# A change to a kernel

A Trainium2 kernel in raw Bass. Each change is traced through the code before it is run; then its result is given, and at the end why.

## The inputs

From the reference program:

~~~python
kernel_name = 'mk_xattn_ffn_d1_seqx_r2_5c1a54'
~~~

The reference program's inputs, by name, type and shape:

~~~text
x: float32 [2, 1024, 2048]
ctx_4096: float32 [2, 2048, 2048]
L0_xattn_x1_scale: float32 [1]
L0_xattn_x1_zp: float32 [1]
L0_xattn_x2_scale: float32 [1]
L0_xattn_x2_zp: float32 [1]
L0_ffn_w_gate: float32 [1024, 2048]
L0_ffn_s_wgate: float32 [1024]
L0_ffn_w_up: float32 [1024, 2048]
L0_ffn_s_wup: float32 [1024]
L0_ffn_w_down: float32 [2048, 1024]
L0_ffn_s_wdown: float32 [2048]
L0_ffn_inv_gate: float32 [2048]
L0_ffn_inv_up: float32 [2048]
L0_ffn_inv_inter: float32 [1024]
~~~

## The kernel

This version passes the check below. Parts that the changes do not touch are left out, as marked.

~~~python
import concourse.bass as bass
from concourse import mybir
from contextlib import ExitStack
EPS = 1e-5
QUANT_FLOOR = 1e-8
INV_QMAX = 1.0 / 127.0
LIMIT = 10.0
CENTRE = 128.0
EXPONENT = 0x7F800000
def build(nc, x, ctx_in, s1_in, z1_in, s2_in, z2_in, w_gate, sw_gate, w_up, sw_up, w_down, sw_down,
          inv_gate, inv_up, inv_inter, out):
    fp32, fp16, bf16 = mybir.dt.float32, mybir.dt.float16, mybir.dt.bfloat16
# ... lines 13 to 15 left out
    B, M, D = x.shape
    I = w_gate.shape[0]
    P = 128
    NT = B * M // P
    TB = NT // B
    KT = D // P
    KI = I // P
    CW = 512
    NCH = D // CW
    BLK = 4
    G1 = NT * NCH
    XR = 6
    CS = 5
    QUADS = B * NCH * 4
    LASTROW = NT // BLK * NCH - 1
# ... lines 31 to 33 left out
    x2_d = nc.dram_tensor("x2_scratch", (NT * P, D), fp32).ap()
    qi_d = nc.dram_tensor("qi_scratch", (NT * P, I), fp16).ap()
    rs_d = nc.dram_tensor("row_scales", (2 * I + D,), fp32).ap()
    with ExitStack() as stack:
        base = (nc.sbuf_base + 63) // 64 * 64
        KB = 1024
        def at(name, kb, shape, dt):
            return nc.alloc_sbuf_tensor_at(name, shape, dt, offset=base + int(kb * KB))
        def sem(name):
            return stack.enter_context(nc.semaphore(name))
        slots_c = at("ctx_slots", 0, [P, 8, KT, CW], fp16)
        slots_w = at("gate_up_slots", 0, [P, 8, KT, 2, CW // 2], fp16)
        slots_d = at("down_slots", 0, [P, 8, KI, 2, CW], fp16)
        X = at("x_tiles", 80, [P, XR, D], fp32)
        Z = 128
        cst = at("ctx_stage", Z, [P, 2, 4, CW], fp32)
        cst_more = [at("ctx_stage2", Z + 16, [P, 4, CW], fp32), at("ctx_stage3", 64, [P, 4, CW], fp32),
                    at("ctx_stage4", 72, [P, 4, CW], fp32)]
        wst = [at("w_stage0", Z + 16, [P, D], fp32), at("w_stage1", Z, [P, D], fp32)]
        whi = [at("w_hi0", Z + 24, [P, D], fp16), at("w_hi1", Z + 8, [P, D], fp16)]
        wlo = [at("w_lo0", Z + 12, [P, D], fp16), at("w_lo1", Z + 36, [P, D], fp16)]
# ... lines 55 to 61 stand in the diff
        swgu_b = at("gate_up_scales_b", Z, [P, 4, CW], fp32)
        gu = at("gate_and_up", Z + 8, [P, 2, CW], fp32)
        invi_b = at("inv_inter_b", Z + 12, [P, I], fp32)
        inter = at("inter_bf16", Z + 24, [P, I], bf16)
        qi8 = at("qi_i8", Z + 24, [P, I], i8)
        qi16 = at("qi_f16", Z + 26, [P, I], fp16)
        QT = [at("qT_even", Z + 28, [P, 2, KT, P], fp16), at("qT_odd", Z + 16, [P, 2, KT, P], fp16)]
        invu_b = at("inv_up_b", Z + 36, [P, D], fp32)
        invg_b = at("inv_gate_b", Z + 44, [P, D], fp32)
        bufB = at("xsu", Z + 52, [P, D], fp32)
        q8 = at("q_i8", Z + 60, [P, D], i8)
        bufA = at("x2_then_xsg", Z + 62, [P, D], fp32)
        hb = at("h_bf16", Z + 70, [P, D], bf16)
        q16 = at("q_f16", Z + 74, [P, D], fp16)
        tmp = at("down_tmp", Z, [P, 4, CW], fp32)
        qiT = at("qiT", Z + 36, [P, XR, KI, P], fp16)
        swd_b = at("down_scale_b", Z + 52, [P, NCH, CW], fp32)
        dst = [at("d_stage0", Z + 62, [P, I], fp32), at("d_stage1", Z + 70, [P, I], fp32)]
        dhi = [at("d_hi0", Z + 66, [P, I], fp16), at("d_hi1", Z + 74, [P, I], fp16)]
        dlo = [at("d_lo0", Z + 68, [P, I], fp16), at("d_lo1", Z + 76, [P, I], fp16)]
        djunk = [at("d_abs_junk0", Z + 66, [P, I], bf16), at("d_abs_junk1", Z + 74, [P, I], bf16)]
        ones = at("ones", Z + 78, [P, P], fp16)
        smalls = at("small_operands", Z + 78.25, [P, 384], fp32)
        assert base + (Z + 79.75) * KB <= nc.sbuf_usable_end
# ... lines 86 to 97 left out
        qp = small(4)
# ... lines 99 to 102 left out
        sw = small(2 * KI + KT)
# ... lines 104 to 108 left out
        ps = stack.enter_context(nc.psum_tensor("ps", [P, 8, CW], fp32))
        params_in, sw_in, setup = sem("params_in"), sem("sw_in"), sem("setup")
# ... lines 111 to 113 left out
        q1t_ready = [sem(f"q1t_ready{i}") for i in range(BLK)]
        x2_stored = [sem(f"x2_stored{i}") for i in range(BLK)]
        c_loaded = [sem(f"c_loaded{i}") for i in range(5)]
        c_quant, c_cast = sem("c_quant"), sem("c_cast")
        acc_step, acc_ready, colsum_done, colbias_ready = sem("acc_step"), sem("acc_ready"), sem("colsum_done"), sem("colbias_ready")
        pe_done, evac_done, xadj_done = sem("pe_done"), sem("evac_done"), sem("xadj_done")
        pool_chain, stats_ready = sem("pool_chain"), sem("stats_ready")
        w_loaded = [sem("w_loaded0"), sem("w_loaded1")]
        hi_moved = [sem("hi_moved0"), sem("hi_moved1")]
        lo_moved = [sem("lo_moved0"), sem("lo_moved1")]
        swa_ready = sem("swa_ready")
        wsum_ready, wsc_step, wsc_ready = sem("wsum_ready"), sem("wsc_step"), sem("wsc_ready")
        hi_ready, lo_ready = sem("hi_ready"), sem("lo_ready")
# ... lines 127 to 131 left out
        xs_ready = [sem("xsg_ready"), sem("xsu_ready")]
        q8_ready = [sem("qg8_ready"), sem("qu8_ready")]
        q16_ready = [sem("qg16_ready"), sem("qu16_ready")]
        qT_ready = [[sem(f"q{n}T_ready{s}") for s in range(2)] for n in "gu"]
        q_step, silu_ready, ev_step = sem("q_step"), sem("silu_ready"), sem("ev_step")
        qi8_ready, qi16_ready, qi_stored = sem("qi8_ready"), sem("qi16_ready"), sem("qi_stored")
        qiT_ready = [sem(f"qiT_ready{s}") for s in range(XR)]
        x2r_loaded = [sem(f"x2r_loaded{s}") for s in range(XR)]
# ... lines 140 to 146 stand in the diff
        chunk_of = [c + NCH * (m // TB) for m, c in groups]
# ... lines 148 to 164 stand in the diff
        jobs_until = [max(n for n, job in enumerate(jobs) if job[0] == k) + 1 for k in range(8)]
        NJ = 2 * KI
        def w_rows(n):
            part, t = jobs[n]
            if part >= 4:
                return w_down[((part - 4) * 4 + t) * P:((part - 4) * 4 + t + 1) * P, :]
# ... lines 171 to 177 stand in the diff
        FIRST = XR * NCH
        groups3 = [(g % XR, g // XR) for g in range(FIRST)]
        def halves(ap):
            return ap.rearrange("p (a b) -> p a b", a=2)
# ... lines 182 to 191 left out
        def _(sp):
            def load_x(m):
                if m >= XR:
                    sp.wait_ge(x2_stored[(m - XR) % BLK], 16 * ((m - XR) // BLK + 1))
                sp.dma_start(X[:, m % XR, :], x_f[m * P:(m + 1) * P, :]).then_inc(x_loaded[m % XR], 16)
            def transpose_x(m):
# ... lines 198 to 234 stand in the diff
                    sp.wait_ge(pe_done, free_at[slot])
                    if slot >= 5:
                        for m in ((10, 11) if slot == 7 else range(NT - BLK, NT)):
                            sp.wait_ge(x2_stored[m % BLK], 16 * (m // BLK + 1))
                    cols = slice(t % 2 * P, (t % 2 + 1) * P)
                    to = [slots_w[:, slot, :, hl, cols] for hl in range(2)]
                    hi, lo = whi[n % 2], wlo[LO_OF[n]]
                else:
                    slot = D_SLOT[k - 4]
# ... lines 244 to 255 stand in the diff
                sp.wait_ge(c_cast, QUADS)
                sp.wait_ge(x2_stored[0], 16)
                sp.dma_start(bufA[:, :], x2_d[0:P, :]).then_inc(x2_loaded, 16)
                sp.wait_ge(pe_done, last_group[11] + 1)
                sp.dma_start(invg_b[:, :], inv_gate.partition_broadcast(P)).then_inc(invg_in, 16)
            def load_invu_first():
                sp.wait_ge(xadj_done, G1)
                sp.dma_start(bufB[:, :], inv_up.partition_broadcast(P)).then_inc(invu_first, 16)
            def transpose_q(which, t, s):
# ... lines 265 to 269 left out
                sp.dma_start_transpose(QT[s][:, which, :, :], q16[:, :]).then_inc(qT_ready[which][s], 16)
            def load_x2(t):
                wait_apart(sp, q8_ready[0], t)
                sp.dma_start(bufA[:, :], x2_d[ds(t * P, P), :]).then_inc(x2_loaded, 16)
            def store_qi(t):
                wait_apart(sp, qi16_ready, t + 1)
# ... lines 276 to 296 stand in the diff
                move_w(n)
            transpose_q(0, 1, 1)
            for b in range(2):
                sp.wait_ge(lo_moved[b], 16 * KI)
            sp.dma_start(invu_b[:, :], inv_up.partition_broadcast(P)).then_inc(invu_in, 16)
            sp.dma_start(invi_b[:, :], inv_inter.partition_broadcast(P)).then_inc(invi_in, 16)
            load_x2(2)
            transpose_q(1, 1, 1)
            def position2(t, s):
                store_qi(t - 1)
                transpose_q(0, t + 1, 1 - s)
                if not isinstance(t, int) or t + 2 < NT:
                    load_x2(t + 2)
                transpose_q(1, t + 1, 1 - s)
            with sp.Fori(0, NT // 2 - 2) as p:
                position2(p * 2 + 1, 1)
# ... lines 313 to 320 stand in the diff
            def slot3(t):
                return t if t < XR else (t - XR) % 5
            def fetch_qi(t):
# ... lines 324 to 328 left out
            def store_out(t):
                q = slot3(t)
                sp.wait_ge(res_ready, FIRST - XR + t + 1 if t < XR else t * NCH + NCH)
                sp.dma_start(out_f[t * P:(t + 1) * P, :], X[:, q, :]).then_inc(out_stored[q], 16)
            sp.wait_ge(xs_ready[1], NT)
# ... lines 334 to 336 left out
            for n in range(NJ + 4, NJ + 7):
                move_w(n)
# ... lines 339 to 341 left out
            move_w(NJ + 7)
            for t in range(3, XR):
                fetch_x2(t)
            for n in range(NJ + 8, NJ + 10):
                move_w(n)
# ... lines 347 to 360 left out
        def _(act):
            act.preload_act_table(ACT.Silu)
            def load_quad(q):
                j, kq = q // 4, q % 4
                if before[q] is not None:
                    act.wait_ge(c_quant, before[q] + 1)
                act.dma_start(stages[stage_of[q]],
                              ctx_f[j // NCH, :, 4 * kq:4 * kq + 4, (j % NCH) * CW:(j % NCH + 1) * CW])\
                   .then_inc(c_loaded[stage_of[q]], 16)
            def cast_quad(q):
                j, kq = q // 4, q % 4
                act.wait_ge(c_quant, q + 1)
                for new in range(QUADS):
                    if before[new] == q:
                        load_quad(new)
                if j >= CS:
# ... lines 377 to 382 stand in the diff
                act.wait_ge(ln_ready, m + 1)
                act.wait_ge(x_loaded[m % XR], 16 * (m // XR + 1))
                if m >= 1:
                    act.wait_ge(xq_ready, m)
# ... lines 387 to 395 stand in the diff
                if j >= CS:
# ... lines 397 to 402 stand in the diff
                act.wait_ge(w_loaded[b], 16 * (n // 2 + 1))
                if n >= 2 and n not in (NJ, NJ + 1):
                    act.wait_ge(hi_moved[b], 16 * (n // 2))
                nc.scalar.activation(junk[:, :], stage[:, :], ACT.Abs, accum_out=wsum[:, b:b + 1]).then_inc(wsum_ready, 1)
            def split_hi(n):
                b = n % 2
                stage, hi = (wst[b], whi[b]) if n < NJ else (dst[b], dhi[b])
                act.wait_ge(wsc_ready, n + 1)
                nc.scalar.activation(hi[:, :], stage[:, :], ACT.Identity, bias=0.0,
                                     scale=wsc[:, b:b + 1]).then_inc(hi_ready, 1)
            def split_next(n):
# ... lines 414 to 419 stand in the diff
                    act.wait_ge(xs_ready[1], t)
                act.wait_ge(x2_loaded, t * 16 + 16)
                nc.scalar.activation(hb[:, :], bufA[:, :], ACT.Identity, bias=b2[:, s:s + 1],
                                     scale=a2[:, s:s + 1]).then_inc(hb_ready, 1)
            def cast_q(which, t, count, s):
                act.wait_ge(q8_ready[which], t + 1)
                if which == 1:
                    act.wait_ge(qT_ready[0][s], count)
                elif not isinstance(t, int) or t >= 1:
# ... lines 429 to 437 stand in the diff
                if g in colsum_at:
# ... lines 439 to 454 stand in the diff
            split_next(P1_JOBS + 2)
            cast_q(0, 1, 16, 1)
            for n in range(P1_JOBS + 3, NJ - 1):
                split_next(n)
            split_hi(NJ - 1)
            def silu(t, half):
                act.wait_ge(evac_done, t * 4 + (G1 + 2 * half + 1))
                nc.scalar.activation(gu[:, 0, :], gu[:, 0, :], ACT.Silu).then_inc(silu_ready, 1)
            def cast_qi(t):
# ... lines 464 to 466 left out
                nc.scalar.activation(qi16[:, :], qi8[:, :], ACT.Copy).then_inc(qi16_ready, 1)
# ... lines 468 to 479 left out
            cast_qi(0)
            position(1, 1, True, 16)
            with act.Fori(1, NT // 2 - 1) as p:
# ... lines 483 to 488 stand in the diff
            for n in range(NJ + 1, NJ + 6):
                split_next(n)
            silu(NT - 1, 1)
            split_next(NJ + 6)
            cast_qi(NT - 1)
            for n in range(NJ + 7, len(jobs)):
                split_next(n)
        @block.gpsimd
        def _(pool):
            steps = [0]
            def link(ins):
# ... lines 500 to 513 stand in the diff
                    pool.wait_ge(rs_stored, 16 * k)
                pool.dma_start(rs_d[k * CW:(k + 1) * CW].rearrange("(t p) -> p t", p=P), swa[:, 4 * k:4 * k + 4],
                               allow_slow_non_contiguous=True).then_inc(rs_stored, 16)
            def spread_scales(k):
                pool.wait_ge(rs_stored, 16 * (k + 1))
                if k < 4:
                    pool.wait_ge(lo_ready, NJ)
                    to = swgu_b[:, k, :]
                else:
                    pool.wait_ge(q8_ready[1], NT)
                    to = swd_b[:, k - 4, :]
                pool.dma_start(to, rs_d[k * CW:(k + 1) * CW].partition_broadcast(P)).then_inc(sw_b_in[k], 16)
# ... lines 526 to 535 left out
            def adjust(g):
                (m, c), j = groups[g], chunk_of[g]
# ... lines 538 to 543 left out
                pool.wait_ge(colbias_ready, j + 1)
                part = X[:, m % XR, c * CW:(c + 1) * CW]
                nc.gpsimd.tensor_tensor(part, part, colb[:, j % CS, :], ALU.add).then_inc(xadj_done, 1)
            pool.wait_ge(scalars_ready, 1)
            for m in range(BLK):
# ... lines 549 to 554 stand in the diff
            link(nc.gpsimd.tensor_scalar(ptmp[:, :], mv2[:, 1:2], EPS, None, ALU.add))
            link(nc.gpsimd.tensor_tensor(a2[:, 0:1], ptmp[:, :], nhalf[:, :], ALU.pow))
            pool.wait_ge(ln_ready, NT)
# ... lines 558 to 562 left out
            nc.gpsimd.tensor_tensor(bufA[:, :], hb[:, :], invg_b[:, :], ALU.mult).then_inc(xs_ready[0], 1)
            pool.wait_ge(invu_first, 16)
            nc.gpsimd.tensor_tensor(bufB[:, :], hb[:, :], bufB[:, :], ALU.mult).then_inc(xs_ready[1], 1)
            chain0 = steps[0]
            def smooth(t, s, between=None):
                first = (t - 1) * 3 + chain0
# ... lines 569 to 571 left out
                pool.wait_ge(pool_chain, first + 1)
                nc.gpsimd.tensor_tensor(a2[:, s:s + 1], ptmp, nhalf, ALU.pow).then_inc(pool_chain, 1)
                wait_apart(pool, pool_chain, first + 2)
                nc.gpsimd.tensor_scalar(pneg, a2[:, s:s + 1], -1.0, None, ALU.mult).then_inc(pool_chain, 1)
                wait_apart(pool, pool_chain, first + 3)
# ... lines 577 to 579 left out
                nc.gpsimd.tensor_tensor(bufA[:, :], hb[:, :], invg_b[:, :], ALU.mult).then_inc(xs_ready[0], 1)
                if between is not None:
                    between()
                pool.wait_ge(q8_ready[1], t)
                nc.gpsimd.tensor_tensor(bufB[:, :], hb[:, :], invu_b[:, :], ALU.mult).then_inc(xs_ready[1], 1)
# ... lines 585 to 594 left out
            def residual(g, q, c, buf, count):
                pool.wait_ge(evac_done, g + (2 * G1 + 1))
                pool.wait_ge(x2r_loaded[q], count)
                part = X[:, q, c * CW:(c + 1) * CW]
                nc.gpsimd.tensor_tensor(part, part, tmp[:, buf, :], ALU.add).then_inc(res_ready, 1)
# ... lines 600 to 613 left out
        def _(dve):
# ... lines 615 to 619 left out
            dve.wait_ge(params_in, 64)
# ... lines 621 to 630 left out
            def quant_quad(q):
                dve.wait_ge(c_loaded[stage_of[q]], quad_in(q))
                if q >= 1:
                    dve.wait_ge(c_cast, q)
                nc.vector.tensor_scalar(cu8[:, :, :], stages[stage_of[q]], is2[:, 0:1], qp[:, 3:4],
                                        ALU.mult, ALU.add).then_inc(c_quant, 1)
            def col_add(q):
                j, kq = q // 4, q % 4
                if kq == 0:
                    return
                dve.wait_ge(c_cast, q + 1)
                part = slots_c[:, j % CS, 4 * kq:4 * kq + 4, :]
                if kq == 1:
                    if j >= 1:
                        dve.wait_ge(colsum_done, j)
                    ins = nc.vector.tensor_tensor(acc[:, :, :], slots_c[:, j % CS, 0:4, :], part, ALU.add)
                else:
                    dve.wait_ge(acc_step, 2 * j + kq - 1)
                    ins = nc.vector.tensor_tensor(acc[:, :, :], acc[:, :, :], part, ALU.add)
                ins.then_inc(acc_ready if kq == 3 else acc_step, 1)
# ... lines 651 to 658 left out
            def ln1_stats(m):
                dve.wait_ge(x_loaded[m % XR], 16 * (m // XR + 1))
                row_stats(X[:, m % XR, :], mv1[:, 2 * m:2 * m + 2], m)
            def evacuate(g):
# ... lines 663 to 665 left out
                part = X[:, m % XR, c * CW:(c + 1) * CW]
                nc.vector.scalar_tensor_tensor(part, ps[:, g % 8, :], s12[:, 0:1], part,
                                               ALU.mult, ALU.add).then_inc(evac_done, 1)
            def split_scale(n):
                b, col = n % 2, 4 * jobs[n][0] + jobs[n][1]
                power = wsc[:, b:b + 1]
                dve.wait_ge(wsum_ready, n + 1)
                if n >= 2:
                    dve.wait_ge(lo_ready, n - 1)
                nc.vector.tensor_scalar(power, wsum[:, b:b + 1], 1e-30, None, ALU.max).then_inc(wsc_step, 1)
                dve.wait_ge(wsc_step, 3 * n + 1)
                nc.vector.tensor_scalar(power.bitcast(u32), power.bitcast(u32), EXPONENT, EXPONENT,
                                        ALU.bitwise_and, ALU.bitwise_xor).then_inc(wsc_step, 1)
                dve.wait_ge(wsc_step, 3 * n + 2)
                nc.vector.tensor_scalar(power, power, 8192.0, None, ALU.mult).then_inc(wsc_ready, 1)
                dve.wait_ge(wsc_ready, n + 1)
                if n >= 1:
                    dve.wait_ge(swa_ready, n)
                nc.vector.reciprocal(wisc[:, :], power).then_inc(wsc_step, 1)
                dve.wait_ge(wsc_step, 3 * n + 3)
                nc.vector.tensor_tensor(swa[:, col:col + 1], sw[:, col:col + 1], wisc[:, :], ALU.mult)\
                  .then_inc(swa_ready, 1)
            def split_lo(n):
                b = n % 2
                stage, hi, lo = (wst[b], whi[b], wlo[LO_OF[n]]) if n < NJ else (dst[b], dhi[b], dlo[b])
                dve.wait_ge(hi_ready, n + 1)
                if n < NJ:
                    if n == P1_JOBS + 1:
                        dve.wait_ge(pe_done, G1)
                    else:
                        old = [m for m in range(n) if LO_OF[m] == LO_OF[n]][-1:]
                        for m in old:
                            dve.wait_ge(lo_moved[m % 2], 16 * (m // 2 + 1))
                elif n >= NJ + 2:
                    dve.wait_ge(lo_moved[b], 16 * (n // 2))
                nc.vector.scalar_tensor_tensor(lo[:, :], stage[:, :], wsc[:, b:b + 1], hi[:, :],
                                               ALU.mult, ALU.subtract).then_inc(lo_ready, 1)
            def split_next(n):
                split_lo(n)
                if n + 1 < len(jobs):
                    split_scale(n + 1)
            def quantise(which, t, s, first):
                buf = (bufA, bufB)[which]
                scale = sgu[:, 2 * s + which:2 * s + which + 1]
                dve.wait_ge(xs_ready[which], t + 1)
                nc.vector.tensor_reduce(amax[:, :], buf[:, :], AX.X, ALU.max, apply_absolute_value=True)\
                  .then_inc(q_step, 1)
                dve.wait_ge(q_step, first + 1)
                if not isinstance(t, int) or t >= 2:
                    dve.wait_ge(evac_done, t * 4 + (G1 - 4))
                nc.vector.tensor_scalar(scale, amax[:, :], INV_QMAX, QUANT_FLOOR, ALU.mult, ALU.max).then_inc(q_step, 1)
                dve.wait_ge(q_step, first + 2)
                if which == 1:
                    dve.wait_ge(q8_ready[0], t + 1)
                elif isinstance(t, int) and t == 1:
                    dve.wait_ge(q8_ready[1], 1)
                elif not isinstance(t, int) or t >= 2:
                    dve.wait_ge(qi8_ready, t - 1)
                nc.vector.reciprocal(rq[:, :], scale).then_inc(q_step, 1)
                dve.wait_ge(q_step, first + 3)
                if which == 1:
                    dve.wait_ge(q16_ready[0], t + 1)
# ... lines 728 to 754 stand in the diff
                    quantise(0, 0, 0, 0)
                if g == 59:
                    quantise(1, 0, 0, 3)
# ... lines 758 to 760 left out
            def evac_gate(t, s, half):
                if half == 1:
                    dve.wait_ge(ev_step, t * STEPS + 2)
                elif not isinstance(t, int) or t >= 1:
# ... lines 765 to 768 left out
                nc.vector.scalar_tensor_tensor(gu[:, 0, :], ps[:, 4 * s + 2 * half, :], sgu[:, 2 * s:2 * s + 1],
                                               swgu_b[:, 2 * half, :], ALU.mult, ALU.mult)\
                  .then_inc(evac_done, 1)
            STEPS = 7
            def evac_up(t, s, half):
                first = t * STEPS + 2 * half
# ... lines 775 to 777 left out
                nc.vector.scalar_tensor_tensor(gu[:, 1, :], ps[:, 4 * s + 2 * half + 1, :], sgu[:, 2 * s + 1:2 * s + 2],
                                               swgu_b[:, 2 * half + 1, :], ALU.mult, ALU.mult)\
                  .then_inc(evac_done, 1)
                dve.wait_ge(evac_done, t * 4 + (G1 + 2 * half + 2))
                dve.wait_ge(silu_ready, t * 2 + (half + 1))
                nc.vector.tensor_tensor(gu[:, 0, :], gu[:, 0, :], gu[:, 1, :], ALU.mult).then_inc(ev_step, 1)
                dve.wait_ge(ev_step, first + 1)
# ... lines 785 to 788 left out
            def quant_inter(t, q_steps, q_readers):
                first = t * STEPS + 4
                dve.wait_ge(ev_step, first)
                dve.wait_ge(evac_done, t * 4 + (G1 + 4))
                both = gu[:, :, :].rearrange("p a b -> p (a b)")
                nc.vector.tensor_tensor(both, inter[:, :], invi_b[:, :], ALU.mult).then_inc(ev_step, 1)
                dve.wait_ge(ev_step, first + 1)
                nc.vector.tensor_reduce(amax[:, :], both, AX.X, ALU.max, apply_absolute_value=True).then_inc(ev_step, 1)
                dve.wait_ge(ev_step, first + 2)
                nc.vector.tensor_scalar(si_now, amax[:, :], INV_QMAX, QUANT_FLOOR, ALU.mult, ALU.max).then_inc(ev_step, 1)
                dve.wait_ge(ev_step, first + 3)
                dve.wait_ge(q8_ready[1], q_readers)
# ... lines 801 to 804 left out
            def position(t, s, ahead):
# ... lines 806 to 810 left out
                    quantise(0, t + 1, 1 - s, t * 7 + 6)
                evac_gate(t, s, 1)
                if ahead:
# ... lines 814 to 820 stand in the diff
            quantise(0, 1, 1, 6)
            for n in range(P1_JOBS + 2, NJ - 1):
                split_next(n)
            split_lo(NJ - 1)
            for b in range(2):
                dve.wait_ge(hi_moved[b], 16 * KI)
# ... lines 827 to 834 left out
            with dve.Fori(1, NT // 2 - 1) as p:
# ... lines 836 to 838 left out
            split_scale(NJ)
            split_next(NJ)
            evac_gate(NT - 1, 1, 0)
            for n in range(NJ + 1, NJ + 3):
                split_next(n)
            evac_up(NT - 1, 1, 0)
            for n in range(NJ + 3, NJ + 6):
# ... lines 846 to 850 left out
            def down(g, t, c, buf, bank):
# ... lines 852 to 854 left out
                nc.vector.scalar_tensor_tensor(tmp[:, buf, :], ps[:, bank, :],
                                               si[:, ds(t, 1)], swd_b[:, c, :], ALU.mult, ALU.mult).then_inc(evac_done, 1)
            for g in range(FIRST):
# ... lines 858 to 861 left out
                if g < 9:
                    split_next(NJ + 7 + g)
            with dve.Fori(0, 2) as p:
                for i in range(5):
                    for c in range(NCH):
                        down(p * (5 * NCH) + ((XR + i) * NCH + c), p * 5 + (XR + i), c, c, 4 * (i % 2) + c)
        @block.tensor
        def _(pe):
            def group1(bank, qslot, slot):
                for k in range(KT):
                    last = nc.tensor.matmul(ps[:, ds(bank, 1), :], q1T[:, qslot, k, :],
                                            slots_c[:, ds(slot, 1), k, :], start=(k == 0), stop=(k == KT - 1))
                last.then_inc(pe_done, 1)
            def colsum(chunk, bank):
                pe.wait_ge(acc_ready, chunk + 1)
                for q in range(4):
# ... lines 878 to 935 stand in the diff
                for b in range(2):
                    pe.wait_ge(hi_moved[b], 8 * jobs_until[k])
                    pe.wait_ge(lo_moved[b], 8 * jobs_until[k])
            with pe.Fori(0, NT // 2) as p:
                for s in range(2):
                    t = p * 2 + s
                    for part in range(4):
                        which, weights = part % 2, pair(part)
                        part_ready(part)
                        pe.wait_ge(qT_ready[which][s], p * 16 + 16)
                        pe.wait_ge(evac_done, t * 4 + (G1 - 8 + part + 1))
                        for k in range(KT):
                            for hl in range(2):
                                last = nc.tensor.matmul(halves(ps[:, 4 * s + part, :]), QT[s][:, which, k, :],
# ... lines 950 to 952 left out
            def group3(bank, q, c):
                for k in range(KI):
                    for hl in range(2):
                        last = nc.tensor.matmul(ps[:, bank, :], qiT[:, q, k, :], slots_d[:, D_SLOT[c], k, hl, :],
                                                start=(k == 0 and hl == 0), stop=(k == KI - 1 and hl == 1))
                last.then_inc(pe_done, 1)
            for g in range(FIRST):
# ... lines 960 to 964 left out
                pe.wait_ge(evac_done, 2 * G1 + g - 7)
                group3(g % 8, m, c)
            with pe.Fori(0, 2) as p:
                for i in range(5):
                    pe.wait_ge(qiT_ready[i], p * 16 + 32)
                    for c in range(NCH):
                        pe.wait_ge(evac_done, p * (5 * NCH) + (2 * G1 + (XR + i) * NCH + c - 3))
# ... lines 972 to 975 left out
def kernel(**inputs):
# ... lines 977 to 982 left out
    for name in _INS:
        a = _np.ascontiguousarray(inputs[name])
        arrays[f"in_{name}"] = a
        args.append(nc.dram_tensor(f"in_{name}", a.shape, _mybir.dt.from_np(a.dtype), kind="ExternalInput").ap())
# ... lines 987 to 990 left out
~~~

## The check

Each version is built for the chip and then run in the instruction-level simulator with its race detector on. The run must end, and the outputs must be finite and agree with the reference within bounds. A version can fail by a data race, a semaphore race, a deadlock, NaN or inf, wrong values, a read of memory that it has not written, or a refusal by the build. The simulator fills memory that was never written with NaN and refuses most reads of bytes that still belong to an earlier tile.

## Change 1, to the kernel above

~~~diff
--- before.py
+++ after.py
@@ -55,7 +55,7 @@
         wjunk = [at("w_abs_junk0", Z + 24, [P, D], bf16), at("w_abs_junk1", Z + 8, [P, D], bf16)]
         q1T = at("q1T", Z + 28, [P, XR, KT, P], fp16)
         colb = at("col_bias", Z + 52, [P, CS, CW], fp32)
-        xq = at("x_q16", Z + 62, [P, D], fp16)
+        xq = [at("x_q16_even", Z + 62, [P, D], fp16), at("x_q16_odd", Z + 74, [P, D], fp16)]
         xi8 = at("x_i8", Z + 66, [P, D], i8)
         acc = at("ctx_colacc", Z + 68, [P, 4, CW], fp16)
         cu8 = at("ctx_u8", Z + 72, [P, 4, CW], u8)
@@ -140,7 +140,7 @@
         res_ready = sem("res_ready")
         out_stored = [sem(f"out_stored{s}") for s in range(XR)]
         groups = [(g % BLK, g // BLK) for g in range(16)]
-        groups += [(BLK + g // NCH, g % NCH) for g in range(16)]
+        groups += [(BLK + g // 8 * 2 + g % 2, g % 8 // 2) for g in range(16)]
         groups += [(2 * BLK + g % BLK, g // BLK) for g in range(16)]
         groups += [(3 * BLK + g // 4 * 2 + g % 2, g % 4 // 2) for g in range(8)]
         groups += [(3 * BLK + g % BLK, 2 + g // BLK) for g in range(8)]
@@ -148,17 +148,18 @@
         last_group = {m: max(g for g in range(G1) if groups[g][0] == m) for m in range(NT)}
         chunk_end = [max(g for g in range(G1) if chunk_of[g] == j) + 1 for j in range(B * NCH)]
         quad_at = {}
-        for j, at_groups in ((1, (0, 1, 2, 3)), (2, (4, 5, 6, 7)), (3, (8, 9, 10, 11)), (4, (16, 18, 20, 22)),
-                             (5, (29, 30, 31, 32)), (6, (33, 34, 35, 36)), (7, (37, 38, 39, 40))):
+        for j, at_groups in ((1, (0, 1, 2, 3)), (2, (4, 5, 6, 7)), (3, (8, 9, 10, 11)), (4, (14, 15, 16, 17)),
+                             (5, (26, 28, 29, 30)), (6, (31, 32, 33, 34)), (7, (35, 36, 37, 38))):
             for i, g in enumerate(at_groups):
                 quad_at[g] = 4 * j + i
+        last_add_at = {0: 0, 4: 1, 8: 2, 12: 3, 18: 4, 31: 5, 35: 6, 39: 7}
         stage_of = [q % 5 if q < 16 else q % 3 for q in range(QUADS)]
         before = [max([p for p in range(q) if stage_of[p] == stage_of[q]], default=None) for q in range(QUADS)]
         stages = [cst[:, 0, :, :], cst[:, 1, :, :]] + [stage[:, :, :] for stage in cst_more]
         def quad_in(q):
             return 16 * sum(stage_of[p] == stage_of[q] for p in range(q + 1))
-        colsum_at = {0: 0, 4: 1, 8: 2, 12: 3, 24: 4, 33: 5, 37: 6, 41: 7}
-        ln_at = {8: 4, 9: 5, 16: 6, 18: 7, 20: 8, 22: 9, 25: 10, 28: 11, 32: 12, 36: 13, 47: 14, 48: 15}
+        colsum_at = {0: 0, 4: 1, 8: 2, 12: 3, 21: 4, 32: 5, 36: 6, 40: 7}
+        ln_at = {12: 4, 13: 5, 18: 6, 19: 7, 21: 8, 22: 9, 25: 10, 27: 11, 39: 12, 40: 13, 48: 14, 49: 15}
         PAIR = [(4, 7), (0, 3), (1, 2), (5, 6)]
         jobs = [(1, 2), (1, 3), (0, 2), (0, 3), (0, 0), (0, 1), (1, 0), (1, 1)]
         jobs += [(k, t) for k in range(2, 8) for t in range(4)]
@@ -171,7 +172,7 @@
             return (w_gate, w_up)[part % 2][(part // 2 * 4 + t) * P:(part // 2 * 4 + t + 1) * P, :]
         free_at = {3: chunk_end[3], 7: last_group[11] + 1, 4: chunk_end[4], 0: chunk_end[5], 1: chunk_end[6],
                    2: chunk_end[7], 5: G1, 6: G1}
-        job_at = {43: 0, 45: 1, 48: 2, 50: 3, 52: 4, 54: 5, 56: 6, 58: 7, 60: 8, 62: 9}
+        job_at = {42: 0, 44: 1, 46: 2, 47: 3, 50: 4, 52: 5, 55: 6, 57: 7, 60: 8, 62: 9}
         P1_JOBS = len(job_at)
         LO_OF = [1 if n % 2 and n > P1_JOBS else 0 for n in range(NJ)]
         D_SLOT, D_FREE = [4, 0, 3, 1], [1, 2, 2, 3]
@@ -198,37 +199,20 @@
                 sp.wait_ge(xq_ready, m + 1)
                 if m >= XR:
                     sp.wait_ge(pe_done, last_group[m - XR] + 1)
-                sp.dma_start_transpose(q1T[:, m % XR, :, :], xq[:, :]).then_inc(q1t_ready[m % BLK], 16)
+                sp.dma_start_transpose(q1T[:, m % XR, :, :], xq[m % 2][:, :]).then_inc(q1t_ready[m % BLK], 16)
             def store_x2(m):
                 sp.wait_ge(evac_done, last_group[m] + 1)
                 sp.dma_start(x2_d[m * P:(m + 1) * P, :], X[:, m % XR, :]).then_inc(x2_stored[m % BLK], 16)
+            load_x(0)
             sp.dma_start(qp[:, 0:1], s1_in.partition_broadcast(P)).then_inc(params_in, 16)
             sp.dma_start(qp[:, 1:2], z1_in.partition_broadcast(P)).then_inc(params_in, 16)
-            sp.dma_start(qp[:, 2:3], s2_in.partition_broadcast(P)).then_inc(params_in, 16)
-            sp.dma_start(qp[:, 3:4], z2_in.partition_broadcast(P)).then_inc(params_in, 16)
-            for m in range(BLK):
+            for m in range(1, BLK):
                 load_x(m)
             for m in range(BLK):
                 transpose_x(m)
             for m in range(BLK, XR):
                 load_x(m)
-            def load_w(n):
-                if n >= NJ:
-                    stage, s = dst[n % 2], n - NJ
-                    if s < 2:
-                        sp.wait_ge(xs_ready[1], NT)
-                        sp.wait_ge(q8_ready[0], NT)
-                        sp.wait_ge(qT_ready[1][1], 16 * (NT // 2))
-                    else:
-                        sp.wait_ge(lo_ready, n - 1)
-                else:
-                    stage = wst[n % 2]
-                    if n >= 2:
-                        sp.wait_ge(lo_ready, n - 1)
-                    else:
-                        sp.wait_ge(c_quant, QUADS)
-                sp.dma_start(stage[:, :], w_rows(n)).then_inc(w_loaded[n % 2], 16)
-            def move_w(n):
+            def move_w(n, parts=(0, 1)):
                 k, t = jobs[n]
                 if n < NJ:
                     slot = PAIR[k][t // 2]
@@ -244,12 +228,12 @@
                     sp.wait_ge(pe_done, 2 * G1 - 4 + D_FREE[k - 4])
                     to = [slots_d[:, slot, :, hl, t * P:(t + 1) * P] for hl in range(2)]
                     hi, lo = dhi[n % 2], dlo[n % 2]
-                sp.wait_ge(hi_ready, n + 1)
-                sp.dma_start_transpose(to[0], hi[:, :]).then_inc(hi_moved[n % 2], 16)
-                sp.wait_ge(lo_ready, n + 1)
-                if n + 2 < len(jobs) and n + 2 != NJ and n + 2 != NJ + 1:
-                    load_w(n + 2)
-                sp.dma_start_transpose(to[1], lo[:, :]).then_inc(lo_moved[n % 2], 16)
+                if 0 in parts:
+                    sp.wait_ge(hi_ready, n + 1)
+                    sp.dma_start_transpose(to[0], hi[:, :]).then_inc(hi_moved[n % 2], 16)
+                if 1 in parts:
+                    sp.wait_ge(lo_ready, n + 1)
+                    sp.dma_start_transpose(to[1], lo[:, :]).then_inc(lo_moved[n % 2], 16)
             def load_x2_first():
                 sp.wait_ge(q1t_ready[(NT - 1) % BLK], 16 * (NT // BLK))
                 sp.wait_ge(colsum_done, B * NCH)
@@ -276,21 +260,20 @@
                 sp.dma_start(qi_d[ds(t * P, P), :], qi16[:, :]).then_inc(qi_stored, 16)
             events = []
             for m in range(NT):
-                events.append((last_group[m] + 0.1, store_x2, (m,)))
+                events.append((last_group[m] + 1.3, store_x2, (m,)))
                 if m + XR < NT:
-                    events.append((last_group[m] + 0.2, load_x, (m + XR,)))
+                    events.append((last_group[m] + 2.8, load_x, (m + XR,)))
             for g, m in ln_at.items():
-                events.append((g + 1.3, transpose_x, (m,)))
-            for n in range(2):
-                events.append((41 + n, load_w, (n,)))
+                events.append((g + 2.3, transpose_x, (m,)))
             for g, n in job_at.items():
                 slot = PAIR[jobs[n][0]][jobs[n][1] // 2]
-                events.append((max(g + 1.5, free_at[slot] + 0.5 + n * 0.01), move_w, (n,)))
-            events.append((50.9, load_x2_first, ()))
+                events.append((max(g + 1.7, free_at[slot] + (1.5 if slot == 7 else 0) + n * 0.01), move_w, (n, (0,))))
+                events.append((max(g + 2.5, free_at[slot] + (1.5 if slot == 7 else 0) + n * 0.01), move_w, (n, (1,))))
+            events.append((51.8, load_x2_first, ()))
             events.append((52.4, load_invu_first, ()))
-            events.append((60.3, load_x2, (1,)))
-            events.append((61.3, transpose_q, (0, 0, 0)))
-            events.append((62.6, transpose_q, (1, 0, 0)))
+            events.append((60.2, load_x2, (1,)))
+            events.append((61.1, transpose_q, (0, 0, 0)))
+            events.append((63.0, transpose_q, (1, 0, 0)))
             for _, what, which in sorted(events, key=lambda e: e[0]):
                 what(*which)
             for n in range(P1_JOBS, NJ):
@@ -313,8 +296,6 @@
                 position2(p * 2 + 2, 0)
             position2(NT - 3, 1)
             position2(NT - 2, 0)
-            load_w(NJ)
-            load_w(NJ + 1)
             store_qi(NT - 2)
             for n in range(NJ, NJ + 4):
                 move_w(n)
@@ -377,6 +358,8 @@
                     act.wait_ge(pe_done, chunk_end[j - CS])
                 nc.scalar.activation(slots_c[:, j % CS, 4 * kq:4 * kq + 4, :], cu8[:, :, :], ACT.Copy,
                                      bias=-CENTRE).then_inc(c_cast, 1)
+            act.dma_start(qp[:, 2:3], s2_in.partition_broadcast(P)).then_inc(params_in, 16)
+            act.dma_start(qp[:, 3:4], z2_in.partition_broadcast(P)).then_inc(params_in, 16)
             for q in range(5):
                 load_quad(q)
             def quantise_x(m):
@@ -387,9 +370,9 @@
                 nc.scalar.activation(xi8[:, :], X[:, m % XR, :], ACT.Identity, bias=b1[:, m:m + 1],
                                      scale=a1[:, m:m + 1]).then_inc(x_quantised, 1)
                 act.wait_ge(x_quantised, m + 1)
-                if m >= 1:
-                    act.wait_ge(q1t_ready[(m - 1) % BLK], 16 * ((m - 1) // BLK + 1))
-                nc.scalar.activation(xq[:, :], xi8[:, :], ACT.Copy,
+                if m >= 2:
+                    act.wait_ge(q1t_ready[(m - 2) % BLK], 16 * ((m - 2) // BLK + 1))
+                nc.scalar.activation(xq[m % 2][:, :], xi8[:, :], ACT.Copy,
                                      accum_out=rowsum[:, m:m + 1]).then_inc(xq_ready, 1)
             def col_bias(j, g):
                 act.wait_ge(colsum_done, j + 1)
@@ -397,6 +380,17 @@
                     act.wait_ge(xadj_done, chunk_end[j - CS])
                 nc.scalar.activation(colb[:, j % CS, :], ps[:, (g + 3) % 8, :], ACT.Identity, bias=0.0,
                                      scale=cbs[:, 0:1]).then_inc(colbias_ready, 1)
+            def load_w(n):
+                if n == NJ or n == NJ + 1:
+                    act.wait_ge(xs_ready[1], NT)
+                    act.wait_ge(q8_ready[0], NT)
+                    act.wait_ge(qT_ready[1][1], 16 * (NT // 2))
+                elif n >= 2:
+                    act.wait_ge(lo_ready, n - 1)
+                else:
+                    act.wait_ge(c_quant, QUADS)
+                stage = (wst if n < NJ else dst)[n % 2]
+                act.dma_start(stage[:, :], w_rows(n)).then_inc(w_loaded[n % 2], 16)
             def split_abs(n):
                 b = n % 2
                 stage, junk = (wst[b], wjunk[b]) if n < NJ else (dst[b], djunk[b])
@@ -414,6 +408,8 @@
                 split_hi(n)
                 if n + 1 < len(jobs):
                     split_abs(n + 1)
+                if n + 2 < len(jobs) and n + 2 not in (NJ, NJ + 1):
+                    load_w(n + 2)
             def h_bf16(t, s):
                 act.wait_ge(ln_ready, t + (NT + 1))
                 if not isinstance(t, int) or t >= 1:
@@ -429,9 +425,14 @@
                     act.wait_ge(qT_ready[1][1 - s], count)
                 nc.scalar.activation(q16[:, :], q8[:, :], ACT.Copy).then_inc(q16_ready[which], 1)
             act.wait_ge(scalars_ready, 1)
-            for q in range(4):
-                cast_quad(q)
-                quantise_x(q)
+            quantise_x(0)
+            cast_quad(0)
+            cast_quad(1)
+            quantise_x(1)
+            cast_quad(2)
+            cast_quad(3)
+            quantise_x(2)
+            quantise_x(3)
             for g in range(G1):
                 if g in quad_at:
                     cast_quad(quad_at[g])
@@ -439,16 +440,19 @@
                     col_bias(colsum_at[g], g)
                 if g in ln_at:
                     quantise_x(ln_at[g])
+                if g == 40:
+                    load_w(0)
+                    load_w(1)
+                if g == 41:
+                    split_abs(0)
                 if g in job_at:
-                    split_abs(job_at[g])
-                    split_hi(job_at[g])
+                    split_next(job_at[g])
                 if g == 54:
                     h_bf16(0, 0)
                 if g == 58:
                     cast_q(0, 0, 16, 0)
                 if g == 61:
                     cast_q(1, 0, 16, 0)
-            split_abs(P1_JOBS)
             split_next(P1_JOBS)
             h_bf16(1, 1)
             split_next(P1_JOBS + 1)
@@ -483,6 +487,8 @@
                 for s in range(2):
                     position(p * 2 + s, s, True, p * 16 + 16)
             position(NT - 2, 0, True, 16 * (NT // 2))
+            load_w(NJ)
+            load_w(NJ + 1)
             split_abs(NJ)
             split_next(NJ)
             silu(NT - 1, 0)
@@ -500,14 +506,15 @@
                 steps[0] += 1
                 ins.then_inc(pool_chain, 1)
                 pool.wait_ge(pool_chain, steps[0])
-            for k in range(4):
-                part = (sw_gate, sw_up)[k % 2][k // 2 * CW:(k // 2 + 1) * CW]
-                pool.dma_start(sw[:, 4 * k:4 * k + 4], part.rearrange("(t p) -> p t", p=P),
-                               allow_slow_non_contiguous=True).then_inc(sw_in, 16)
-            pool.dma_start(sw[:, 2 * KI:], sw_down.rearrange("(t p) -> p t", p=P),
-                           allow_slow_non_contiguous=True).then_inc(sw_in, 16)
             nc.gpsimd.memset(ones[:, :], 1.0).then_inc(const_ready, 1)
             link(nc.gpsimd.memset(nhalf[:, :], -0.5))
+            def load_scales():
+                for k in range(4):
+                    part = (sw_gate, sw_up)[k % 2][k // 2 * CW:(k // 2 + 1) * CW]
+                    pool.dma_start(sw[:, 4 * k:4 * k + 4], part.rearrange("(t p) -> p t", p=P),
+                                   allow_slow_non_contiguous=True).then_inc(sw_in, 16)
+                pool.dma_start(sw[:, 2 * KI:], sw_down.rearrange("(t p) -> p t", p=P),
+                               allow_slow_non_contiguous=True).then_inc(sw_in, 16)
             def store_scales(k):
                 pool.wait_ge(swa_ready, jobs_until[k])
                 if k:
@@ -549,6 +556,8 @@
                 ln1_scalars(m)
             for g in range(G1):
                 adjust(g)
+                if g == BLK * NCH:
+                    load_scales()
                 if g in ln_at:
                     ln1_scalars(ln_at[g])
             pool.wait_ge(mv_ready, NT + 1)
@@ -728,27 +737,32 @@
                 elif not isinstance(t, int) or t >= 1:
                     dve.wait_ge(q16_ready[1], t)
                 nc.vector.tensor_scalar(q8[:, :], buf[:, :], rq[:, 0:1], None, ALU.mult).then_inc(q8_ready[which], 1)
-            for q in range(4):
-                ln1_stats(q)
-                quant_quad(q)
-                if q:
-                    col_add(q - 1)
-            dve.wait_ge(sw_in, 16 * 5)
+            ln1_stats(0)
+            quant_quad(0)
+            quant_quad(1)
+            ln1_stats(1)
+            quant_quad(2)
+            col_add(1)
+            quant_quad(3)
+            col_add(2)
+            ln1_stats(2)
+            ln1_stats(3)
             for g in range(G1):
                 if g in quad_at:
                     quant_quad(quad_at[g])
                     if quad_at[g] % 4:
                         col_add(quad_at[g] - 1)
-                if g in colsum_at:
-                    col_add(colsum_at[g] * 4 + 3)
+                if g in last_add_at:
+                    col_add(last_add_at[g] * 4 + 3)
                 evacuate(g)
                 if g in ln_at:
                     ln1_stats(ln_at[g])
-                if g - 1 in job_at:
-                    split_lo(job_at[g - 1])
+                if g == 41:
+                    dve.wait_ge(sw_in, 16 * 5)
+                    split_scale(0)
                 if g in job_at:
-                    split_scale(job_at[g])
-                if g == 52:
+                    split_next(job_at[g])
+                if g == 53:
                     dve.wait_ge(x2_loaded, 16)
                     row_stats(bufA, mv2[:, 0:2], NT)
                 if g == 57:
@@ -814,7 +828,6 @@
                     quantise(1, t + 1, 1 - s, t * 7 + 9)
                 evac_up(t, s, 1)
                 quant_inter(t, t * 7 + (13 if ahead else 7), t + (2 if ahead else 1))
-            split_scale(P1_JOBS)
             split_next(P1_JOBS)
             ln2_stats(1, 1)
             split_next(P1_JOBS + 1)
@@ -878,58 +891,47 @@
                     last = nc.tensor.matmul(ps[:, ds(bank, 1), :], ones[:, :], acc[:, q, :],
                                             start=(q == 0), stop=(q == 3))
                 last.then_inc(colsum_done, 1)
-            def row(r, blk, chunk, colsum_behind=None):
+            def row(r, blk, chunk, summed=None):
                 bank = (r % 2) * 4
-                next_bank = ((r + 1) % 2) * 4 if colsum_behind == 1 else None
                 pe.wait_ge(c_cast, chunk * 4 + 4)
-                if blk == 2:
-                    pe.wait_ge(colbias_ready, chunk + 1)
                 for mi in range(BLK):
                     m = blk * BLK + mi
-                    if mi == 3 and colsum_behind == 0:
-                        pe.wait_ge(colbias_ready, chunk + 1)
+                    if mi == 3 and summed is not None:
+                        pe.wait_ge(colbias_ready, summed + 1)
                     if not isinstance(r, int) or r >= 2:
                         pe.wait_ge(evac_done, r * 4 + (mi - 7))
                     pe.wait_ge(q1t_ready[mi], blk * 16 + 16)
                     group1(bank + mi, m % XR, chunk % CS)
-                    if mi == 0 and colsum_behind == 0:
+                    if mi == 0 and summed is not None:
                         if not isinstance(r, int) or r >= 2:
                             pe.wait_ge(evac_done, r * 4 - 4)
-                        colsum(chunk, bank + 3)
-                    if mi == 1 and colsum_behind == 1:
-                        pe.wait_ge(evac_done, r * 4 - 3)
-                        colsum(chunk + 1, next_bank)
+                        colsum(summed, bank + 3)
+            def two_tiles(first, m, chunk, bank):
+                for i in range(2):
+                    pe.wait_ge(evac_done, first + (i - 7))
+                    pe.wait_ge(q1t_ready[(m + i) % BLK], 16 * (m // BLK) + 16)
+                    group1(bank + i, (m + i) % XR, chunk % CS)
             pe.wait_ge(const_ready, 1)
             row(0, 0, 0, 0)
-            row(1, 0, 1, 0)
+            row(1, 0, 1, 1)
             with pe.Fori(2, NCH) as r:
-                row(r, 0, r, 0)
-            for mi in range(BLK):
-                m, first = BLK + mi, BLK * NCH + mi * NCH
-                def tile_group(c):
-                    pe.wait_ge(q1t_ready[mi], 32)
-                    pe.wait_ge(evac_done, c + (first - 7))
-                    group1(c + 4 * (mi % 2), m % XR, c)
-                if mi == 2:
-                    tile_group(0)
-                    pe.wait_ge(evac_done, first - 4)
-                    colsum(NCH, 3)
-                    with pe.Fori(1, NCH - 1) as c:
-                        tile_group(c)
-                    pe.wait_ge(colbias_ready, NCH + 1)
-                    tile_group(NCH - 1)
-                else:
-                    with pe.Fori(0, NCH) as c:
-                        tile_group(c)
+                row(r, 0, r, r)
+            with pe.Fori(0, 2) as c:
+                two_tiles(c * 2 + 4 * BLK, BLK, c, c * 2)
+            pe.wait_ge(evac_done, 13)
+            two_tiles(20, BLK, 2, 4)
+            pe.wait_ge(evac_done, 16)
+            colsum(NCH, 3)
+            two_tiles(22, BLK, 3, 6)
+            pe.wait_ge(colbias_ready, NCH + 1)
+            with pe.Fori(0, NCH) as c:
+                two_tiles(c * 2 + 6 * BLK, BLK + 2, c, c * 2)
             with pe.Fori(2 * NCH, 3 * NCH - 1) as r:
-                row(r, 2, r - NCH, 1)
+                row(r, 2, r - NCH, r - (NCH - 1))
             row(3 * NCH - 1, 2, 2 * NCH - 1)
             for two in range(2):
                 with pe.Fori(0, 2) as c:
-                    for i in range(2):
-                        pe.wait_ge(evac_done, c * 2 + (3 * BLK * NCH + 4 * two + i - 7))
-                        pe.wait_ge(q1t_ready[2 * two + i], 64)
-                        group1(c * 2 + (4 * two + i), (3 * BLK + 2 * two + i) % XR, (c + NCH) % CS)
+                    two_tiles(c * 2 + (12 + two) * BLK, 3 * BLK + 2 * two, c + NCH, c * 2 + 4 * two)
             with pe.Fori(3 * NCH + 2, 4 * NCH) as r:
                 row(r, 3, r - 2 * NCH)
             def part_ready(k):
~~~

### Trace

1. Hunks in order.
 - `xq` becomes two buffers: Z+62 as before, Z+74 new.
 - Groups 16 to 31 go two tiles at a time. `quad_at`, `colsum_at`, `ln_at` and `job_at` are retimed, and `last_add_at` is new.
 - SP: `transpose_x` reads `xq[m % 2]`, two parameter loads and `load_w` leave the queue, `move_w` gets `parts`, and the events are retimed.
 - ACT: it gains the two parameter loads and `load_w`. `quantise_x` waits for the transpose of m-2, and `split_next` is issued at the `job_at` groups.
 - Pool: the `sw` loads move into `load_scales` after group 16.
 - DVE: the preamble is reordered, last adds follow `last_add_at`, and the `sw_in` wait moves to g = 41.
 - PE: `row` takes `summed`, `two_tiles` is new, and the colsum of chunk 4 is placed among groups 20 to 23 in bank 3.

2. Shapes. NCH = 4 and CW = 512, so D = 2048, KT = 16, and NT = 16 with G1 = 64. The odd `xq` takes 4 KiB, Z+74 to Z+78. `cu8` ends at Z+74 and `ones` starts at Z+78, so no phase-1 buffer is overlapped. `q16` shares these bytes, and its first write is `cast_q(0, 0, 16, 0)` at g = 58, after the bufA load that waits for `q1t_ready[3]` at 64, which is tile 15. The last odd tile is 15, so the odd half closes.

3. The even half. Is tile 14's transpose finished before bufA (Z+62 to Z+70) is loaded? `load_x2_first` waits `q1t_ready[(NT - 1) % BLK]`, tile 15 only. With one buffer, quantise_x(15) waited for tile 14; now it waits for tile 13. Between `transpose_x(14)` at 50.3 and the load at 51.8 SP issues only `transpose_x(15)`. The other waits are `colsum_done` 8, `c_cast` 32 and `x2_stored[0]` 16, none of which needs tile 14. The Trainium skill's DMA page says completion is not FIFO per issuing engine. Two transposes of equal spread would in practice have finished reading in order, but no wait of SP on tile 14's own count states it. This is a possible race, and it remains open.

4. New group order. Groups 16 to 23 are (4,0), (5,0), (4,1), (5,1), (4,2), (5,2), (4,3), (5,3). PE runs `two_tiles(c * 2 + 4 * BLK, BLK, c, c * 2)`:
 - c = 0 gives groups 16, 17 in banks 0, 1.
 - c = 1 gives 18, 19 in banks 2, 3.
 - `two_tiles(20, BLK, 2, 4)` gives 20, 21 in banks 4, 5.
 - Then 22, 23 go to banks 6, 7.

 DVE reads `ps[:, g % 8, :]`, so the tile placement agrees.

5. The colsum of chunk 4. PE issues `pe.wait_ge(evac_done, 16)` and then `colsum(NCH, 3)`. Bank 3 was last written by group 19, whose evacuation makes `evac_done` 20. Does another wait supply the missing order? `colsum` waits `acc_ready` for chunk+1 = 5. That increment comes from col_add(19), which `last_add_at` puts at g = 18, and DVE issues it before `evacuate(18)` and `evacuate(19)`. So the wait covers evacuations through group 17 at most. The waits inside `two_tiles(20, ...)` are 13 and 14. Nothing on PE before this colsum waits for 20.

6. Consequence. As soon as col_add(19) completes, PE may start the first of four matmuls into bank 3, with `start=(q == 0)`. DVE still has `evacuate(18)` and then `evacuate(19)` to issue, and the latter reads bank 3. The write and the read are on different engines, in the same bank and the same partitions, with no semaphore between them. The PSUM page of the Trainium skill says hardware does not arbitrate this and that such a pair at once is a bank collision. Even without coincidence, group 19's product can be overwritten. The lines that open `evacuate` are left out. A wait there on group 19's own `pe_done` would not hold PE back.

7. The reader of the sum. `colsum_at` has 21: 4, and `col_bias` reads `ps[:, (g + 3) % 8, :]`, so bank (21 + 3) % 8 = 0. The sum went into bank 3. Bank 0 holds group 16's product, so the column bias of chunk 4 would be wrong on every schedule. For comparison, g = 0 gives 3, g = 4 gives 7, g = 32 gives 3 and g = 36 gives 7, matching `bank + 3` in `row`; only chunk 4 disagrees. The later `colbias_ready` wait for NCH + 1 precedes group 24, which writes bank 0, so that reuse is held.

8. Could a deadlock come earlier? For colsum(0), DVE issues col_add(3) at g = 0 before evacuating group 0, and PE runs group 0 first. For colsum(1), col_add(7) comes at g = 4, after quads 4 to 7 at g = 0 to 3. Tile 4 is quantised at g = 12 and transposed at 14.3, before which SP needs only `evac_done` 13 or 14. Tile 10's load at 24.8 follows `store_x2(4)` at 23.3 and `store_x2(5)` at 24.3, so it needs `evac_done` 24; its stats come at g = 25. Tile 14's load at 46.8 precedes its stats at g = 48. No cycle appears up to the fault.

9. Weight staging. ACT issues load_w(0) and load_w(1) at g = 40 after `c_quant` 32, and `split_abs(0)` follows at 41. DVE waits `sw_in` 80 at g = 41, while Pool issues those loads after adjust(16). split_next(0) on ACT makes `split_abs(1)` before DVE's split_scale(1) needs `wsum_ready` 2. load_w(n + 2) waits `lo_ready` n + 1, which DVE gives in the same step. These close.

10. Parameters. `s2` and `z2` now load from ACT into `qp[:, 2:4]`, and DVE still waits `params_in` for 64, the sum of all four loads. This closes.

11. Ranking. The first fault met is at groups 19 to 21: PE overwrites bank 3 while evacuate(19) is unordered with it, and the missing order holds on every schedule. The misread of bank 0 would give wrong values, but only in the compared output. The tile 14 reuse of bufA comes later. The forecast is a race report on PSUM bank 3.

Verdict before the run: it fails with a data race (chance of passing: 3 in 100).

### Result

The version failed with a data race.

~~~text
PsumBankConflict: PSUM bank conflict (core 0): DVE READ(ps) and the earlier PE WRITE(ps) both use PSUM bank 3, partitions 0-31, and nothing orders them: the earlier instruction is PE instruction #370 and engine DVE is only synchronized with PE instructions through #336.
Prior Instruction I-4353 :  PE Matmult out=[dt.float32@ps_set+1536:[[4096, 128], [1, 512]]] in=[dt.float16@ctx_colacc_70_set+512:[[2048, 128], [1, 512]], dt.float16@ones_98_set:[[128, 128], [1, 128]]] start_tensor_calc=False stop_tensor_calc=False tile_size=(128, 128) tile_position=(0, 0) 
Current Instruction I-2250 : DVE TensorScalarPtr wait:S[xadj_done]>=20 out=[dt.float32@x_tiles_52_set+10752:[[12288, 128], [1, 512]]] in=[dt.float32@ps_set+1536:[[4096, 128], [1, 512]], dt.float32@small_operands_99_set+135:[[384, 128], [1, 1]], dt.float32@x_tiles_52_set+10752:[[12288, 128], [1, 512]]] op0=AluOpType.mult reverse0=False op1=AluOpType.add reverse1=False apply_transpose=False is_tensor_scalar_addr=False is_scalar_tensor_tensor=True is_tensor_tensor_scan=False negate_second_output=False  update:S[evac_done]++1
~~~

## Trying a fix

Steps 5 to 7 found it: I-4353 is `colsum(NCH, 3)`, I-2250 is `evacuate(19)`, both in bank 3. A repair needs the bank that `col_bias` reads at g = 21, bank 0, and group 16's evacuation, count 17. For step 3's doubt about the even `xq` the patch adds a wait for tile 14's transpose too.

~~~diff
--- before.py
+++ after.py
@@ -236,4 +236,5 @@
                     sp.dma_start_transpose(to[1], lo[:, :]).then_inc(lo_moved[n % 2], 16)
             def load_x2_first():
+                sp.wait_ge(q1t_ready[(NT - 2) % BLK], 16 * (NT // BLK))
                 sp.wait_ge(q1t_ready[(NT - 1) % BLK], 16 * (NT // BLK))
                 sp.wait_ge(colsum_done, B * NCH)
@@ -921,6 +922,6 @@
             pe.wait_ge(evac_done, 13)
             two_tiles(20, BLK, 2, 4)
-            pe.wait_ge(evac_done, 16)
-            colsum(NCH, 3)
+            pe.wait_ge(evac_done, 17)
+            colsum(NCH, 0)
             two_tiles(22, BLK, 3, 6)
             pe.wait_ge(colbias_ready, NCH + 1)
~~~

Bank 0 is free once `evac_done` is 17, DVE gives that before `col_add(19)` at g = 18, and group 24 waits for `colbias_ready` 5, so neither race nor cycle remains there. The added SP wait follows `transpose_x(14)` at 50.3 in the queue, so it can be met. The remaining risk is a hidden fault in the retimed weight moves or in left-out waits; the recounted orders close, so a pass is likely. Chance of passing: 82 in 100.

The patched version passed the check.

The run confirms the colsum move: the patch cures the fault and keeps the new group order. It does not show that the added wait for tile 14's transpose was needed, since that hunk was not run alone, and the patched version was not run on a chip. That wait holds the load of `bufA`, and whatever SP issues after it, until tile 14's transpose has completed. The printed wait for 13 before `two_tiles(20, BLK, 2, 4)` is redundant, because `two_tiles` waits for 13 itself.

## Why change 1 failed

The rule that decides is in the PSUM page of the Trainium skill: two engines may not use one bank and quadrant at once. Before the change, the colsum of chunk 4 waited for 24 - 4 = 20 evacuations before it wrote bank 3, and `col_bias` at g = 24 read that same bank. A chip would be harmed: group 19's product can be overwritten, and the bias is read from the wrong bank.

The trace in hindsight. The forecast of the trace was right, and steps 5 and 6 decided it. Step 6 named the left-out opening of `evacuate`, but did not rest on it.

Step 7's second fault is gone from the patched version, where writer and reader both use bank 0; its wrong values were never run to the end.

Step 3's doubt was closed in the patched version by a wait. Within one ring a later write comes after an earlier read, but a DMA's packets may be spread over several engines. The completion wait for tile 14 makes the order explicit.

To carry over. When groups are reordered and a shared accumulation bank is kept, recompute which group last used that bank, the evacuation count that frees it, and the bank index its reader derives from the group number.
